# A change to a kernel

A Trainium2 kernel in raw Bass. Each change is traced through the code before it is run; then its result is given, and at the end why.

## The inputs

From the reference program:

~~~python
kernel_name = 'mk_seq_preln_d1_jaxref_r8_9dc5e4'
~~~

The reference program's inputs, by name, type and shape:

~~~text
L0_attn_x: float32 [4, 1024, 128]
L0_attn_Wq: float32 [1024, 128]
L0_attn_Wk: float32 [1024, 128]
L0_attn_Wv: float32 [1024, 128]
L0_attn_Wo: float32 [128, 1024]
L0_attn_bo: float32 [128]
L0_ffn_w_gate: float32 [352, 128]
L0_ffn_w_up: float32 [352, 128]
L0_ffn_w_down: float32 [128, 352]
~~~

## The kernel

This version passes the check below. Parts that the changes do not touch are left out, as marked.

~~~python
import math
from contextlib import ExitStack
import concourse.bass as bass
from concourse import mybir
F32 = mybir.dt.float32
F32R = mybir.dt.float32r
BF16 = mybir.dt.bfloat16
F16 = mybir.dt.float16
U32 = mybir.dt.uint32
ALU = mybir.AluOpType
ACT = mybir.ActivationFunctionType
AX = mybir.AxisListType
P = 128
B, N, DIM = 4, 1024, 128
HEADS, DH = 16, 64
FF = 352
PAIRS = HEADS // 2
NPAIR = B * PAIRS
TILES = B * N // P
TB = N // P
HALF = N // 2
JT = N // P
IT = HALF // P
SLOTS = JT
QB = 16
FFC = [(0, 128), (128, 128), (256, 96)]
SCALE = float(DH) ** -0.5
LN_EPS = 1e-5
SM_EPS = 1e-10
LIFT = 64.0
MAX_UNIT = 1024.0
TINY = 2.0 ** -126
EPS_LIFTED = SM_EPS * math.exp(SCALE * LIFT)
VC = 1 + DH
MAGIC_HALF = 1.5 * 2.0 ** 22
EXPONENT = 0x7F800000
MB, X0, X1 = range(3)
JOBS = [("m", X1, (0, 1), (0, 2), (0, 2)), ("k0", X0, (0, 1), (0, 2), (0, 2)), ("k1", MB, (0, 2), (0, 3), (0, 3)),
        ("q0", X0, (0, 5), (0, 6), (0, 6)), ("t0", X1, (0, 6), (0, 7), None),
        ("m", X1, (1, 1), (1, 2), (1, 2)), ("o0", X0, (1, 1), None, (1, 2)), ("q1", MB, (1, 2), (1, 3), (1, 3)),
        ("t1", X0, (1, 5), (1, 6), None), ("x", MB, (1, 5), (1, 6), None),
        ("g0", MB, (1, 7), (2, 0), (2, 2)), ("h0", MB, (1, 7), (2, 0), None), ("w2", MB, (1, 7), (2, 0), None),
        ("m", X1, (2, 1), (2, 2), (2, 2)), ("o1", X0, (2, 1), None, (2, 2)),
        ("h1", MB, (2, 3), (2, 4), None), ("w0", MB, (2, 3), (2, 4), None),
        ("u0", X1, (2, 5), None, (2, 6)), ("n0", X0, (2, 5), (2, 6), (2, 6)),
        ("g1", MB, (2, 7), (3, 0), (3, 2)), ("d", MB, (2, 6), None, (2, 7)), ("w1", MB, (2, 7), (3, 0), None),
        ("m", X1, (3, 1), (3, 2), (3, 2)), ("u1", X0, (3, 1), None, (3, 2)), ("v0", MB, (3, 3), (3, 4), (3, 4)),
        ("v1", X0, (3, 5), (3, 6), (3, 6)), ("n1", X1, (3, 5), (3, 6), (3, 6))]
ON_PE, ON_ACT, ON_DVE = 2, 3, 4
AT_ROOT, AT_STATS, AT_NORM = (2, 0), (2, 0), (2, 3)
AT_X, AT_X_END = ((2, 6), (3, 2), (3, 4), (3, 6)), ((0, 0), (1, 0))
AT_H_BEGIN, AT_H = ((3, 6),), ((0, 0), (0, 4), (1, 0), (1, 4), (1, 6))
AT_LN_STATS, AT_LN_MEAN, AT_LN = ((1, 0), (1, 4)), (1, 6), ((1, 2), (1, 4), (2, 0), (2, 2))
AT_W = ((1, 0), (1, 0), (1, 4), (1, 6), (1, 6), (1, 6))
AT_W2 = ((2, 2), (2, 2), (2, 4), (2, 6), (2, 6), (2, 6))
W_QUANT = ((5, AT_W), (7, AT_W2), (8, AT_W))
AT_W_LIFT = {AT_W: (1, 5), AT_W2: (2, 5)}
AT_X_LIFT, AT_H_LIFT = (3, 5), (0, 5)
FIRST_FFN = PAIRS + 1
EARLY = (B - 1) * TB
TWOS = EARLY // 2
VALUES = {1: ((0, 0),), 2: ((0, 1),), 3: ((0, 2),), 4: ((1, 0),), 5: ((0, 3),), 6: ((1, 1),), 7: ((1, 2), (1, 3))}
W_TURNS = ((1, 0), (0, 0), (2, 0), (2, 1), (1, 1), (0, 1))
def wait(eng, sem, n):
    if isinstance(n, int) and n <= 0:
        return
    eng.wait_ge(sem, n)
def flags(r):
    return 2 <= r <= NPAIR + 1, 1 <= r <= NPAIR, r < NPAIR
def ffn_two(r, stage):
    at = r - FIRST_FFN - stage
    return at // 2 if at >= 0 and at % 2 == 0 and at // 2 < TWOS else None
def runs(r, n):
    prev, cur, nxt = flags(r)
    name = JOBS[n][0][0]
    if name in "qkv":
        return nxt
    if name in "to":
        return prev
    if name in "xgu":
        return ffn_two(r, 1) is not None
    if name in "hd":
        return ffn_two(r, 2) is not None
    if name == "n":
        return 2 <= r <= 2 * (B - 1) and r % 2 == 0
    if name == "w":
        return r == W_QUANT[int(JOBS[n][0][1])][0]
    return cur if JOBS[n][ON_PE][0] < 3 else nxt
def job_before(r, n):
    for back in range(2):
        if r - back < 0:
            return None
        for m in reversed(range(n if back == 0 else len(JOBS))):
            if JOBS[m][1] == JOBS[n][1] and runs(r - back, m):
                return m, back
    return None
def job_ready(g, r, n):
    def of(r, last=len(JOBS)):
        return sum(1 for m in range(last) if JOBS[m][1] == JOBS[n][1] and runs(r, m))
    return sum(of(a) for a in range(r)) + of(r) * (g - r) + of(r, n + 1)
def has_max(r, k):
    prev, cur, nxt = flags(r)
    return cur if k < 2 else nxt
def job_ahead(r, k, s, bank):
    for back in range(2):
        places = [(JOBS[m][ON_PE], m) for m in range(len(JOBS)) if r >= back and JOBS[m][1] == bank and runs(r - back, m)
                  and (back or JOBS[m][ON_PE] < (k, s))]
        if places:
            place, m = max(places)
            return m, back, (r - back, *place)
    return None
def maxima_ahead(r, k, s):
    for back in range(r + 1):
        for a in reversed(range(8)):
            at = (a // 2, 4 * (a % 2))
            if (back or at <= (k, s)) and has_max(r - back, at[0]):
                return 4 * (4 * (r - back - 1) + at[0] + 2) + 2 * (a % 2), (r - back, *at)
    return None
def jobs_at(engine, r, k, s):
    return [n for n, job in enumerate(JOBS) if job[engine] == (k, s) and runs(r, n)]
def build(nc, x, wq, wk, wv, wo, bo, w_gate, w_up, w_down, out):
    with ExitStack() as ctx:
        def sb(name, shape, dt=F32):
            return ctx.enter_context(nc.sbuf_tensor(name, shape, dt))
        def psum(name, shape):
            return ctx.enter_context(nc.psum_tensor(name, shape, F32))
        def sem(name):
            return ctx.enter_context(nc.semaphore(name))
        ident = sb("ident", [P, P])
        x2 = sb("x2", [P, B, TB, DIM])
        xT = [sb(f"xT_{part}", [P, B, N], F16) for part in ("high", "low")]
        xn = sb("xn", [P, TB, DIM])
        bo_b = sb("bo_b", [P, DIM])
        eps = sb("ln_eps", [P, TB])
        half = sb("minus_half", [P, TB])
        minus = sb("minus_one", [P, TB])
        nmr = sb("minus_mean_rstd", [P, TB])
        var_eps = sb("var_eps", [P, TB])
        stats = sb("stats", [P, TB, 6])
        mv = sb("mv", [P, TB, 2])
        rstd = sb("rstd", [P, TB])
        q_hl = [sb(f"q_hl{n}", [P, N], F16) for n in range(4)]
        q_hm = [sb(f"q_hm{n}", [P, N], F16) for n in range(4)]
        k_hh = [sb(f"k_hh{n}", [P, N], F16) for n in range(4)]
        k_l1 = [sb(f"k_l1{n}", [P, N], F16) for n in range(4)]
        q_parts = [sb(f"q_{part}", [P, N], F16) for part in ("high", "low")]
        k_parts = [sb(f"k_{part}", [P, N], F16) for part in ("high", "low")]
        w_scale = sb("w_scale", [P, 3, PAIRS])
        qk_scale = sb("qk_scale", [P, PAIRS])
        head_top = sb("head_top", [PAIRS, 2])
        head_diag = sb("head_diag", [PAIRS, 2, PAIRS])
        ones_8 = sb("ones_8", [PAIRS, P])
        exp_scale = sb("exp_scale", [P, 2, PAIRS])
        k_inv = sb("k_inv", [P, PAIRS])
        k_scale = sb("k_scale", [P, PAIRS])
        lift = sb("lift", [P, 1])
        w_inv = sb("w_inv", [P, 3, PAIRS])
        wT = [sb(f"wT_{part}", [P, 3, PAIRS, P], F16) for part in ("high", "low")]
        wo_s = sb("wo_s", [P, PAIRS, DIM])
# ... lines 160 to 176 left out
        mb = [psum("mb", [P, 512]), sm_banks[2], sm_banks[3]]
# ... lines 178 to 187 left out
        s_wt = sem("w_turned")
# ... lines 189 to 200 left out
        s_hi = sem("hi_made")
        s_lo = sem("lo_made")
        s_dqh = [sem(f"q_high_placed{h}") for h in range(2)]
        s_dql = [sem(f"q_low_placed{h}") for h in range(2)]
# ... lines 205 to 214 left out
        s_mh = sem("max_row_high_made")
        s_mr = sem("max_row_low_made")
        s_md = [sem(f"max_rows_placed{n}") for n in range(2)]
        s_pv = sem("pv_done")
# ... lines 219 to 225 left out
        s_out = sem("out_written")
        w_banks = [st[0], st[1], st[0], st[1], ob, mb[MB]]
        ffn = Ffn(nc, sb, sem, st, sm_banks[0:2], sm_banks[2:4], [ob, mb[MB]], probs, p_low, xn,
                  (stats, mv, var_eps, rstd), (eps, half, minus))
        def output_of(g, q, k):
            pq, pk = (q, k - 2) if k >= 2 else (1 - q, k + 2)
            return 4 * (g - 1) + k - 2, pq, pk // 2, (pk % 2) * IT
        def taken(m, g):
            name, unit = JOBS[m][0], JOBS[m][ON_PE][0]
            c = int(name[1:] or 0)
            if name[0] in "qk":
                return s_lo, 4 * g + (0 if name[0] == "k" else 2) + c + 1
            if name[0] == "v":
                return s_v, 2 * g + c + 1
# ... lines 240 to 249 left out
            if name[0] in ffn.taken:
                return ffn.taken[name[0]], 2 * ffn_two(g, 2 if name[0] == "h" else 1) + c + 1
            return s_mr, 4 * (g - 1) + unit + 2
        x_t = x.rearrange("b (t p) d -> p b t d", p=P)
        out_t = out.rearrange("b (t p) d -> p (b t) d", p=P)
        block = ctx.enter_context(nc.Block())
        def rounds(eng, body):
            def alone(r):
                body(r, r, (r + 1) % 2)
            for r in range(NPAIR + 2):
                alone(r)
        @block.sync
        def _(sp):
# ... lines 263 to 270 left out
            def round_(g, r, q):
                prev, cur, nxt = flags(r)
                def place_max(k):
                    head, half = (k + 1) // 2 % 2, (k + 1) % 2
                    n, u = 2 * (q if k < 3 else 1 - q) + head, (k + 1) % 2
                    wait(sp, s_mr, 4 * (g - 1) + k + 2)
                    for part, rows in enumerate((m_high, m_low)):
                        sp.dma_start(q_hm[n][part:part + 1, half * HALF:(half + 1) * HALF]
                                     .rearrange("a (t i) -> a t i", t=IT), rows[u][:, :]).then_inc(s_md[u], 16)
# ... lines 280 to 283 left out
                if nxt:
                    n = 2 * (1 - q)
                    wait(sp, s_hi, 4 * g + 2)
                    for h in range(2):
                        high = k_parts[0][h * DH:(h + 1) * DH, :]
                        sp.dma_start(k_hh[n + h][0:DH, :], high).then_inc(s_dkh[h], 16)
                        sp.dma_start(k_hh[n + h][DH:P, :], high).then_inc(s_dkh[h], 16)
                    wait(sp, s_lo, 4 * g + 2)
                    for h in range(2):
                        sp.dma_start(k_l1[n + h][DH:P, :], k_parts[1][h * DH:(h + 1) * DH, :]).then_inc(s_dkl[h], 16)
                if cur:
                    place_max(1)
                if nxt:
                    wait(sp, s_hi, 4 * g + 4)
                    for h in range(2):
                        high = q_parts[0][h * DH:(h + 1) * DH, :]
                        sp.dma_start(q_hl[n + h][0:DH, :], high).then_inc(s_dqh[h], 16)
                        if r:
                            sp.dma_start(q_hm[n + h][DH:P, :], high).then_inc(s_dqh[h], 16)
                    wait(sp, s_lo, 4 * g + 4)
                    for h in range(2):
                        sp.dma_start(q_hl[n + h][DH:P, :], q_parts[1][h * DH:(h + 1) * DH, :]).then_inc(s_dql[h], 16)
                if cur:
                    place_max(2)
                if ffn_two(r, 2) is not None:
                    ffn.store(sp, out_t, s_out, x2, ffn_two(r, 2))
                if nxt:
                    place_max(3)
            rounds(sp, round_)
            ffn.sync(sp, out_t, s_out, x2)
        @block.gpsimd
        def _(pool):
            pool.memset(half[:, :], -0.5).then_inc(s_hf, 1)
            pool.memset(minus[:, :], -1.0).then_inc(s_hf, 1)
            pool.memset(eps[:, :], LN_EPS).then_inc(s_hf, 1)
            pool.memset(ident[:, :], 0.0).then_inc(s_id, 1)
            pool.wait_ge(s_id, 1)
            pool.affine_select(out=ident[:, :], in_=ident[:, :], compare_op=ALU.not_equal, fill=1.0,
                               base=0, pattern=[[-1, P]], channel_multiplier=1).then_inc(s_id, 1)
            for n in range(4):
                pool.memset(k_l1[n][0:DH, :].bitcast(F32), 0.0).then_inc(s_kz, 1)
            for n in range(4):
                pool.memset(q_hm[n][0:DH, :].bitcast(F32), 0.0).then_inc(s_qz, 1)
            ffn.constants(pool)
            pool.wait_ge(s_hf, 3)
            def root(b):
                pool.wait_ge(s_dl, 3 * b + 3)
                pool.tensor_tensor(var_eps[:, :], mv[:, :, 1], eps[:, :], ALU.add).then_inc(s_rs, 1)
                pool.wait_ge(s_rs, 4 * b + 1)
                pool.tensor_tensor(rstd[:, :], var_eps[:, :], half[:, :], ALU.pow).then_inc(s_rs, 1)
                pool.tensor_tensor(nmr[:, :], mv[:, :, 0], minus[:, :], ALU.mult).then_inc(s_rs, 1)
                pool.wait_ge(s_rs, 4 * b + 3)
                pool.tensor_tensor(nmr[:, :], nmr[:, :], rstd[:, :], ALU.mult).then_inc(s_rs, 1)
            def bias(b):
                pool.wait_ge(s_xn, 4 * (b + 1))
                pool.tensor_tensor(x2[:, b, :, :], x2[:, b, :, :],
                                   bo_b[:, :].unsqueeze(1).to_broadcast([P, TB, DIM]), ALU.add).then_inc(s_bo, 1)
            root(0)
            def scale_w(m, a, b):
                return pool.tensor_tensor(w_raw[:, m, a:b, :], w_raw[:, m, a:b, :],
                                          w_inv[:, m, a:b].unsqueeze(2).to_broadcast([P, b - a, DIM]), ALU.mult)
            pool.wait_ge(s_vs, 5)
            scale_w(1, 0, 4).then_inc(s_kh, 1)
            scale_w(1, 4, 8).then_inc(s_ws[1], 1)
            pool.wait_ge(s_vs, 9)
            scale_w(2, 0, 8).then_inc(s_ws[2], 1)
            pool.wait_ge(s_wl[3], 16)
            pool.tensor_tensor(wo_s[:, :, :], wo_s[:, :, :], w_scale[:, 2, :].unsqueeze(2).to_broadcast([P, PAIRS, DIM]),
                               ALU.mult).then_inc(s_ws[3], 1)
            pool.wait_ge(s_kz, 4)
            for n in range(4):
                pool.memset(k_l1[n][0:2, :], MAX_UNIT).then_inc(s_k1, 1)
            pool.wait_ge(s_c, 16)
            bias(0)
            def round_(g, r, q):
                prev, cur, nxt = flags(r)
                for k in range(4):
                    for s in range(SLOTS):
                        if cur:
                            wait(pool, s_ex, 32 * (g - 1) + 8 * k + s + 1)
                            low_part(k % 2, s).then_inc(s_lp, 1)
                        if ffn_two(r, 0) is not None and (k, s) == AT_ROOT:
                            ffn.root(pool, ffn_two(r, 0))
                        if 1 <= r < 2 * B - 1 and r % 2 and (k, s) == AT_ROOT:
                            root((r + 1) // 2)
                        if 3 <= r < 2 * B and r % 2 and (k, s) == (3, SLOTS - 1):
                            bias(r // 2)
            def low_part(b, j):
                p = probs[b][:, j, :]
                return pool.tensor_tensor(p_low[b][:, j, :], p, p.bitcast(BF16)[:, 1::2], ALU.subtract)
            rounds(pool, round_)
            ffn.gpsimd(pool)
        @block.tensor
        def _(pe):
            pe.wait_ge(s_id, 2)
            def turn_x(bank, b, c):
                pe.wait_ge(s_xn, 4 * b + 2 * c + 2)
                for t in range(4):
                    last = pe.transpose(bank[:, t * P:(t + 1) * P], xn[:, 4 * c + t, :], ident[:, :])
                return last
            def turn_w(m, h, bank):
                for a in range(4):
                    last = pe.transpose(bank[:, a * P:(a + 1) * P], w_raw[:, m, 4 * h + a, :], ident[:, :])
                last.then_inc(s_wt, 1)
            pe.wait_ge(s_ks, 1)
            pe.transpose(sm_banks[0][0:PAIRS, 0:P], qk_scale[:, :], ident[:, :]).then_inc(s_kt, 1)
            turn_x(mb[X0], 0, 0).then_inc(s_xt, 1)
            pe.wait_ge(s_kh, 1)
            turn_w(1, 0, st[0])
            turn_x(mb[MB], 0, 1).then_inc(s_xt, 1)
            pe.wait_ge(s_ks, 4)
            pe.matmul(sm_banks[0][:, P:P + 2 * PAIRS], ones_8[:, :], head_diag[:, :, :].rearrange("c h a -> c (h a)"),
                      start=True, stop=True).then_inc(s_kt, 1)
            pe.wait_ge(s_ws[0], 1)
            turn_w(0, 0, st[1])
            def turn_rest():
                pe.wait_ge(s_we, 2)
                pe.wait_ge(s_ws[2], 1)
                turn_w(2, 0, st[0])
                turn_w(2, 1, st[1])
                pe.wait_ge(s_ws[1], 1)
                turn_w(1, 1, ob)
                wait(pe, s_lo, 4)
                turn_w(0, 1, mb[MB])
            def of_pair(w, m, g):
                return w[:, m, bass.ds(g % PAIRS, 1), :].rearrange("p a n -> p (a n)")
            def of_batch(x, g, at, n):
                return x[:, bass.ds(g // PAIRS, 1), at:at + n].rearrange("p a n -> p (a n)")
            def job(name, g, r, q, n):
                bank = mb[JOBS[n][1]]
                c = int(name[1:] or 0)
                before = job_before(r, n)
                maxima = maxima_ahead(r, *JOBS[n][ON_PE]) if JOBS[n][1] != MB else None
                if maxima is not None and (before is None or maxima[1] > (r - before[1], *JOBS[before[0]][ON_PE])):
                    wait(pe, s_mx, maxima[0] + 1)
                elif before is not None:
                    wait(pe, *taken(before[0], g - before[1]))
                if r == 0 and name == "v0":
                    pe.wait_ge(s_we, 6)
                if r == 0 and name[0] in "kq":
                    pe.wait_ge(s_xe, c + 1)
                    pe.wait_ge(s_we, 1 + "kq".index(name[0]))
                if name[0] in "qk":
                    for w, a in ((0, 0), (0, 1), (1, 0)):
                        last = pe.matmul(bank[:, :], of_pair(wT[w], "qk".index(name[0]), g), of_batch(xT[a], g, c * HALF, HALF),
                                         start=(w == 0 and a == 0), stop=(w == 1))
                elif name[0] == "v":
                    for t in range(4):
                        for a, w in ((0, 0), (0, 1), (1, 0)):
                            last = pe.matmul(bank[:, t * P:(t + 1) * P], of_batch(xT[a], g, (4 * c + t) * P, P),
                                             of_pair(wT[w], 2, g), start=(w == 0 and a == 0), stop=(a == 1))
                elif name[0] == "t":
                    wait(pe, s_on, 8 * (g - 1) - 2 * (1 - c))
                    for t in range(4):
                        last = pe.transpose(bank[:, t * P:(t + 1) * P], o_n[1 - q][:, 4 * c + t, :], ident[:, :])
                elif name[0] == "o":
                    wait(pe, s_ot, 2 * (g - 2) + c + 1)
                    for t in range(4):
                        last = pe.matmul(bank[:, t * P:(t + 1) * P], oT[:, (4 * c + t) * P:(4 * c + t + 1) * P],
                                         wo_s[:, bass.ds((g - 2) % PAIRS, 1), :].rearrange("p a n -> p (a n)"),
                                         start=True, stop=True)
                elif name[0] == "n":
                    last = turn_x(bank, r // 2, c)
                elif name[0] == "w":
                    last = ffn.turn_weights(pe, bank, c, ident)
                elif name[0] in "xguhd":
                    last = ffn.job(pe, name[0], c, bank, ffn_two(r, 2 if name[0] in "hd" else 1), ident)
                else:
                    unit = JOBS[n][ON_PE][0]
                    wait(pe, s_mx, 4 * (4 * (g - 1) + unit + 2))
                    last = pe.transpose(bank[0:IT, 0:P], negm[(unit + 1) % 2][:, :], ident[:, :])
                last.then_inc(mb_ready[JOBS[n][1]], 1)
            def round_(g, r, q):
                prev, cur, nxt = flags(r)
                if r == 1:
                    pe.wait_ge(s_init, 4)
                    pe.wait_ge(s_k1, 4)
                    pe.wait_ge(s_ws[3], 1)
                for k in range(4):
                    head, half = k // 2, k % 2
                    unit = 4 * (g - 1) + k
                    def scores(d):
                        n = 2 * q + 1 if k < 2 else 2 * (1 - q)
                        h = n % 2
                        if k % 2 == 0 and d == 0:
                            wait(pe, s_dkh[h], 32 * (g + (1 if k else 0)))
                            wait(pe, s_dqh[h], 32 * (g + (1 if k else 0)))
                        earlier = maxima_ahead(r, k, 4 * d - 1)
                        for bank in (X0, X1):
                            last = job_ahead(r, k, 4 * d, bank)
                            if last is not None and (earlier is None or last[2] >= earlier[1]):
                                wait(pe, *taken(last[0], g - last[1]))
                        for a in range(2):
                            pair = 4 * (unit + 2) + 2 * d + a
                            wait(pe, s_mx, pair - 1)
                            t = half * IT + 2 * d + a
                            for h, q_rows in enumerate((q_hl[n], q_hm[n])):
                                rows = slice(h * DH, (h + 1) * DH)
                                last = pe.matmul(sm_banks[2 * (1 - a) + h], q_rows[rows, t * P:(t + 1) * P],
                                                 k_hh[n][rows, h * 512:(h + 1) * 512], start=True, stop=True)
                            last.then_inc(s_sm, 2)
                    for s in range(SLOTS):
                        slot = 8 * k + s
                        if has_max(r, k) and s % 4 == 0:
                            scores(s // 4)
                        if cur:
                            n = 2 * q + head
                            if s == 0:
                                wait(pe, s_md[k % 2], 32 * (2 * (g - 1) + k // 2 + 1))
                                if half == 0:
                                    wait(pe, s_dkl[head], 16 * g)
                                    wait(pe, s_dql[head], 16 * g)
                            wait(pe, s_ex, 32 * (g - 1) + slot - 1)
                            pe.matmul(st[s % 2][:, :], k_hh[n][:, s * P:(s + 1) * P],
                                      q_hl[n][:, half * HALF:(half + 1) * HALF], start=True, stop=False)
                            pe.matmul(st[s % 2][:, :], k_l1[n][:, s * P:(s + 1) * P],
                                      q_hm[n][:, half * HALF:(half + 1) * HALF], start=False, stop=True
                                      ).then_inc(s_st, 1)
                        if prev if k == 0 else cur:
                            pq, ph = (1 - q, 1) if k == 0 else (q, (k - 1) // 2)
                            for low, t in VALUES.get(s, ()):
                                if (low, t) == (0, 0):
                                    wait(pe, s_ob, unit - 1)
                                    wait(pe, s_ex, 8 * unit)
                                    if k == 1:
                                        wait(pe, s_v, 2 * g)
                                if (low, t) == (1, 0):
                                    wait(pe, s_lp, JT * unit)
# ... lines 512 to 537 left out
        def _(act):
            def high_x(b, c, bank):
                nc.scalar.activation(xT[0][:, b, c * HALF:(c + 1) * HALF], bank[:, :], ACT.Copy).then_inc(s_xh, 1)
            def high_w(n):
                m, h = W_TURNS[n]
                act.wait_ge(s_wt, n + 1)
                nc.scalar.activation(wT[0][:, m, 4 * h:4 * h + 4, :].rearrange("p a n -> p (a n)"), w_banks[n][:, :],
                                     ACT.Copy).then_inc(s_wh, 1)
# ... lines 546 to 549 left out
            act.wait_ge(s_xt, 1)
            high_x(0, 0, mb[X0])
            high_w(0)
            act.wait_ge(s_xt, 2)
            high_x(0, 1, mb[MB])
            high_w(1)
            def take(name, g, r, q, m):
# ... lines 557 to 592 left out
            def normed(b, c):
                act.wait_ge(s_rs, 4 * b + 4)
                if c == 0:
                    wait(act, s_xe, 2 * b)
                for t in range(2 * c, 2 * c + 2):
                    last = nc.scalar.activation(xn[:, t, :], x2[:, b, t, :], ACT.Identity, bias=nmr[:, t:t + 1],
                                                scale=rstd[:, t:t + 1])
                last.then_inc(s_xn, 1)
            def out_taken(g, q, k):
                at = output_of(g, q, k)[0]
                wait(act, s_pv, at + 1)
                nc.scalar.activation(o_raw[k % 2][:, :, :].rearrange("p t n -> p (t n)"), ob[:, 0:IT * VC], ACT.Copy
                                     ).then_inc(s_ob, 1)
            def round_(g, r, q):
                prev, cur, nxt = flags(r)
                for k in range(4):
                    unit = 4 * (g - 1) + k
                    for s in range(SLOTS):
                        if s == 0 and (prev if k < 2 else cur):
                            out_taken(g, q, k)
                        if 2 <= r <= 2 * (B - 1) and r % 2 == 0 and (k, s) in AT_LN:
                            normed(r // 2, AT_LN.index((k, s)))
                        ffn.beside_scalar(act, r, (k, s))
                        if ffn_two(r, 0) is not None and (k, s) == AT_NORM:
                            ffn.normed(act, x2, ffn_two(r, 0))
                        for n in jobs_at(ON_ACT, r, k, s):
# ... lines 619 to 635 left out
            def scaled(g, q, k, first):
                at, pq, head, tile = output_of(g, q, k)
                wait(act, s_nr, at + 1)
                for t in range(first, first + 2):
                    last = nc.scalar.activation(o_n[pq][:, tile + t, head * DH:(head + 1) * DH], o_raw[k % 2][:, t, 1:VC],
                                                ACT.Copy, scale=rden[:, k % 2, t:t + 1])
                last.then_inc(s_on, 1)
# ... lines 643 to 645 left out
        def _(dve):
            def ln_stats(b, c):
                if c == 0:
                    dve.wait_ge(s_x[b], 16)
                    wait(dve, s_dl, 3 * b)
                for t in range(4 * c, 4 * c + 4):
                    last = nc.vector.bn_stats(stats[:, t, :], x2[:, b, t, :])
                last.then_inc(s_dl, 1)
            def ln_mean(b):
                dve.wait_ge(s_dl, 3 * b + 2)
                wait(dve, s_xn, 4 * b)
                for t in range(TB):
                    last = nc.vector.bn_aggr(mv[:, t, :], stats[:, t, :])
                last.then_inc(s_dl, 1)
            def ln(b, c):
                if c == 0:
                    dve.wait_ge(s_rs, 2)
                for t in range(2 * c, 2 * c + 2):
                    last = nc.vector.tensor_scalar(xn[:, t, :], x2[:, b, t, :], mv[:, t, 0:1], rstd[:, t:t + 1],
                                                   ALU.subtract, ALU.mult)
                last.then_inc(s_xn, 1)
            def low_x(b, c, bank):
                high = xT[0][:, b, c * HALF:(c + 1) * HALF]
                dve.wait_ge(s_xh, 2 * b + c + 1)
                nc.vector.tensor_tensor(xT[1][:, b, c * HALF:(c + 1) * HALF], bank[:, :], high, ALU.subtract
                                        ).then_inc(s_xe, 1)
# ... lines 672 to 678 left out
            def top(m):
                dve.wait_ge(s_wl[m], 16)
                nc.vector.tensor_reduce(w_inv[:, m, :], w_raw[:, m, :, :], AX.X, ALU.max, apply_absolute_value=True
                                        ).then_inc(s_vs, 1)
# ... lines 683 to 696 left out
            def head_tops():
                dve.wait_ge(s_kt, 1)
                nc.vector.tensor_reduce(head_top[:, :], sm_banks[0][0:PAIRS, 0:P].rearrange("a (h d) -> a h d", h=2),
                                        AX.X, ALU.max).then_inc(s_ks, 1)
                dve.wait_ge(s_ks, 2)
                nc.vector.tensor_scalar(head_top[:, :], head_top[:, :], TINY, None, ALU.max).then_inc(s_ks, 1)
                dve.wait_ge(s_ks, 3)
                nc.vector.tensor_tensor(head_diag[:, :, :], ident[0:PAIRS, 0:PAIRS].unsqueeze(1).to_broadcast([PAIRS, 2, PAIRS]),
                                        head_top[:, :].unsqueeze(2).to_broadcast([PAIRS, 2, PAIRS]), ALU.mult).then_inc(s_ks, 1)
            def head_scales():
                dve.wait_ge(s_kt, 2)
                tops = sm_banks[0][:, P:P + 2 * PAIRS].rearrange("p (h a) -> p h a", h=2)
                nc.vector.tensor_scalar(exp_scale[:, :, :], tops, SCALE, None, ALU.mult).then_inc(s_ks, 1)
                for h in range(2):
                    rows = slice(h * DH, (h + 1) * DH)
                    nc.vector.reciprocal(k_inv[rows, :], tops[rows, h, :]).then_inc(s_ks, 1)
                dve.wait_ge(s_ks, 7)
                nc.vector.tensor_tensor(k_scale[:, :], qk_scale[:, :], k_inv[:, :], ALU.mult).then_inc(s_ks, 1)
            def low_w(n):
                m, h = W_TURNS[n]
                dve.wait_ge(s_wh, n + 1)
                nc.vector.tensor_tensor(wT[1][:, m, 4 * h:4 * h + 4, :].rearrange("p a n -> p (a n)"), w_banks[n][:, :],
                                        wT[0][:, m, 4 * h:4 * h + 4, :].rearrange("p a n -> p (a n)"), ALU.subtract
                                        ).then_inc(s_we, 1)
            dve.wait_ge(s_id, 2)
            head_tops()
            low_x(0, 0, mb[X0])
            low_w(0)
            head_scales()
            low_x(0, 1, mb[MB])
            low_w(1)
            top(2)
            scales(2, 3, 6)
            def take(name, g, r, q, m):
                bank, c = mb[JOBS[m][1]], int(name[1:] or 0)
                cols = slice(c * HALF, (c + 1) * HALF)
                if name[0] == "q":
                    wait(dve, s_hi, 4 * g + 2 + c + 1)
                    for h in range(2 * (1 - c)):
                        wait(dve, s_dql[h], 16 * g)
                    nc.vector.tensor_tensor(q_parts[1][:, cols], bank[:, :], q_parts[0][:, cols], ALU.subtract
                                            ).then_inc(s_lo, 1)
                elif name[0] == "k":
                    wait(dve, s_hi, 4 * g + c + 1)
                    for h in range(2 * (1 - c)):
                        wait(dve, s_dkl[h], 16 * g)
                    nc.vector.scalar_tensor_tensor(out=k_parts[1][:, cols], in0=bank[:, :],
                                                   scalar=k_scale[:, g % PAIRS:g % PAIRS + 1], in1=k_parts[0][:, cols],
                                                   op0=ALU.mult, op1=ALU.subtract).then_inc(s_lo, 1)
                elif name[0] == "m":
                    u, number = (JOBS[m][ON_PE][0] + 1) % 2, 4 * (g - 1) + JOBS[m][ON_PE][0] + 2
                    wait(dve, s_mh, number)
                    nc.vector.scalar_tensor_tensor(out=m_low[u][:, :], in0=bank[0:IT, 0:P], scalar=1.0 / MAX_UNIT,
                                                   in1=m_high[u][:, :], op0=ALU.mult, op1=ALU.subtract).then_inc(s_mr, 1)
                elif name[0] == "v":
                    part = v[1 - q][:, 4 * c:4 * c + 4, :, :]
                    wait(dve, s_vh, 2 * g + c + 1)
                    nc.vector.tensor_tensor(part[:, :, :, 2 + DH:2 + 2 * DH], bank[:, :].rearrange("p (t h d) -> p t h d", t=4, h=2),
                                            part[:, :, :, 2:2 + DH], ALU.subtract).then_inc(s_v, 1)
                elif name[0] == "n":
                    low_x(r // 2, c, bank)
                elif name[0] in "gud":
                    wait(dve, mb_ready[JOBS[m][1]], job_ready(g, r, m))
                    ffn.take_vector(dve, name[0], c, bank, x2, ffn_two(r, 2 if name == "d" else 1))
                elif name[0] == "o":
                    dst = x2[:, bass.ds((g - 2) // PAIRS, 1), 4 * c:4 * c + 4, :].rearrange("p a t d -> p (a t d)")
                    wait(dve, mb_ready[JOBS[m][1]], job_ready(g, r, m))
                    if r <= 2 or r == FIRST_FFN:
                        dve.wait_ge(s_bo, 1 if r <= 2 else B)
                    wait(dve, s_x2, 2 * (g - 2) + c)
                    nc.vector.tensor_tensor(dst, dst, bank[:, :], ALU.add).then_inc(s_x2, 1)
            def reciprocals(g, q, k):
                at = output_of(g, q, k)[0]
                wait(dve, s_ob, at + 1)
                nc.vector.tensor_scalar(den[:, k % 2, :], o_raw[k % 2][:, :, 0], EPS_LIFTED, None, ALU.add).then_inc(s_dn, 1)
                wait(dve, s_dn, at + 1)
                nc.vector.reciprocal(rden[:, k % 2, :], den[:, k % 2, :]).then_inc(s_nr, 1)
            def round_(g, r, q):
                prev, cur, nxt = flags(r)
                for k in range(4):
                    unit = 4 * (g - 1) + k
                    for s in range(SLOTS):
                        if has_max(r, k) and s % 4 < 2:
                            pair = 4 * (unit + 2) + 2 * (s // 4) + s % 4
                            wait(dve, s_sm, 2 * (pair + 1))
                            banks = sm[:, 2 * (1 - s % 4):2 * (1 - s % 4) + 2, :]
                            nc.vector.tensor_reduce(negm[k % 2][:, pair % 4:pair % 4 + 1], banks.rearrange("p a n -> p (a n)"),
                                                    AX.X, ALU.max, negate=True).then_inc(s_mx, 1)
                        if s == 0 and (prev if k < 2 else cur):
                            reciprocals(g, q, k)
                        for n in jobs_at(ON_DVE, r, k, s):
                            take(JOBS[n][0], g, r, q, n)
                        if r == 0 and (k, s) == (3, 3):
                            for n in range(2, 6):
                                low_w(n)
                        if 1 <= r < 2 * B - 1 and r % 2:
                            if (k, s) in AT_LN_STATS:
                                ln_stats((r + 1) // 2, AT_LN_STATS.index((k, s)))
                            if (k, s) == AT_LN_MEAN:
                                ln_mean((r + 1) // 2)
                        for n, (at, places) in enumerate(W_QUANT):
                            for part, place in enumerate(places):
                                if r == at and (k, s) == place:
                                    ffn.quant_weights(dve, n, part)
                        ffn.beside_vector(dve, x2, r, (k, s))
                        if r == NPAIR + 1:
                            if (k, s) == (1, 5):
                                dve.wait_ge(s_x2, 2 * NPAIR - 1)
                                ffn.late_stats(dve, x2, 0)
                            if (k, s) == (2, 3):
                                dve.wait_ge(s_x2, 2 * NPAIR)
                                ffn.late_stats(dve, x2, 1)
                                dve.wait_ge(s_pv, 4 * NPAIR)
                                ffn.late_x(dve, x2, 0)
                            if (k, s) == (3, 1):
                                ffn.late_x(dve, x2, 1)
            rounds(dve, round_)
            ffn.vector(dve, x2)
ALL_BUT_LAST = -1
class Ffn:
    STEPS = 10
    LATE = (TILES - EARLY) // 2
    def __init__(self, nc, sb, sem, st, sm, ob, mb, probs, p_low, xn, ln_small, ln_consts):
        self.nc = nc
        self.gate, self.up, self.turn, self.down = st, sm, ob, mb
        self.wgu = sb("wgu", [P, 6, DIM])
        self.wd = sb("wd", [P, FF])
        self.wguT = sb("wguT", [P, 2, FF])
        self.wdT = sb("wdT", [P, 3, DIM])
        self.eps, self.half, self.minus = ln_consts
        self.spare = sb("spare", [P, 1])
        w = 2 * FF
        small = sb("q_small", [P, 3, 2 * FF // QB])
        self.small = (small[:, 0, :], small[:, 1, :], small[:, 2, :],
                      sb("qv", [P, w])[:, :], sb("qw", [P, w])[:, :])
        self.st1 = sb("stats1", [P, 2, 6])
        self.mv1 = sb("mv1", [P, 2, 2])
        self.ve1 = sb("var_eps1", [P, 2])
        self.rs1 = sb("rstd1", [P, 2])
        self.nm1 = sb("minus_mean_rstd1", [P, 2])
        flat, at = xn[:, :, :].rearrange("p t d -> p (t d)"), FF
        self.th = flat[:, 0:FF]
        self.xq, self.xqT1 = flat[:, at:at + 2 * DIM], flat[:, at + 2 * DIM:at + 4 * DIM]
        flat = self.wgu[:, :, :].rearrange("p c d -> p (c d)")
        self.ha = flat[:, 0:FF]
        self.hq = sb("hidden", [P, 2 * FF])
        self.hT1 = sb("hiddenT", [P, 2, 3, P])
        nb = 2 * FF // QB
        small = self.wd[:, 0:4 * nb].rearrange("p (a n) -> p a n", a=4)
        flat = probs[0][:, :, :].rearrange("p a b -> p (a b)")
        self.big = [(small[:, 0, :], small[:, 2 + n, :], small[:, 1, :],
                     flat[:, n * 2 * FF:(n + 1) * 2 * FF], flat[:, 2 * N:2 * N + 2 * FF]) for n in range(2)]
        self.xqT = flat[:, 3 * N:4 * N]
        flat = probs[1][:, :, :].rearrange("p a b -> p (a b)")
        self.sg, self.ga, *self.h = (flat[:, n * 2 * FF:(n + 1) * 2 * FF].rearrange("p (t n) -> p t n", t=2)
                                     for n in range(4))
        self.hT = flat[:, 3 * N:3 * N + 2 * 3 * P].rearrange("p (t c n) -> p t c n", t=2, c=3)
        flat = p_low[0][:, :, :].rearrange("p a b -> p (a b)").bitcast(F32)
        self.xn = flat[:, 0:N].rearrange("p (t d) -> p t d", t=TB)
        self.g2 = flat[:, N:N + 2 * FF].rearrange("p (t n) -> p t n", t=2)
        self.xc = [self.xqT[:, n * 2 * P:(n + 1) * 2 * P] for n in range(self.LATE)]
        self.st8, self.mv8, self.ve8, self.rs8 = ln_small
        self.s_wz = sem("w_zeroed")
        self.s_wl = sem("ffn_w_loaded")
        self.s_q = sem("quant_step")
        self.s_we = sem("wT_made")
        self.s_st = sem("ln2_stats_step")
        self.s_rt = sem("ln2_root_step")
        self.s_xn = sem("ln2_done")
        self.s_xqT = sem("xqT1_made")
        self.s_th = sem("tanh_made")
        self.s_ha = sem("gate_taken")
        self.s_hm = sem("hidden_made")
        self.s_hT = sem("hT1_made")
        self.s_fin = sem("tile_final")
        self.taken = {"x": self.s_xqT, "g": self.s_ha, "u": self.s_hm, "h": self.s_hT, "d": self.s_fin}
        self.s_xt = sem("late_x_turned")
        self.s_xe = sem("late_xT_made")
        self.s_gu = sem("late_gate_up_ready")
        self.s_si = sem("late_tanh_made")
        self.s_lg = sem("late_gate_taken")
        self.s_h = sem("late_hidden_made")
        self.s_ht = sem("late_h_turned")
        self.s_he = sem("late_hT_made")
        self.s_dn = sem("late_down_ready")
        self.s_lq = sem("late_quantised")
        self.s_lf = sem("late_tile_final")
    def load(self, sp, w_gate, w_up, w_down):
        sp.wait_ge(self.s_wz, 1)
        for n, w in enumerate((w_gate, w_up)):
            sp.dma_start(self.wgu[:, 3 * n:3 * n + 2, :], w[0:2 * P, :].rearrange("(c p) d -> p c d", p=P)
                         ).then_inc(self.s_wl, 16)
            sp.dma_start(self.wgu[0:FF - 2 * P, 3 * n + 2, :], w[2 * P:FF, :]).then_inc(self.s_wl, 16)
        sp.dma_start(self.wd[:, :], w_down).then_inc(self.s_wl, 16)
    def constants(self, pool):
        pool.memset(self.wgu[:, :, :], 0.0).then_inc(self.s_wz, 1)
    def quant(self, dve, scratch, data, width, at, part=None):
        nc, q = self.nc, self.s_q
        nb = width // QB
        amax, scale, inv = (a[:, 0:nb] for a in scratch[0:3])
        v, w = (a[:, 0:width] for a in scratch[3:5])
        def blocks(a):
            return a.rearrange("p (n k) -> p n k", k=QB)
        def spread(a):
            return a.unsqueeze(2).to_broadcast([P, nb, QB])
        if part in (ALL_BUT_LAST, 0):
            nc.vector.tensor_reduce(amax, blocks(data), AX.X, ALU.max, apply_absolute_value=True).then_inc(q, 1)
            dve.wait_ge(q, at + 1)
            nc.vector.tensor_scalar(scale, amax, 1.0 / 6.0, 1e-12, ALU.mult, ALU.max).then_inc(q, 1)
        if part in (ALL_BUT_LAST, 1):
            dve.wait_ge(q, at + 2)
            nc.vector.tensor_scalar(inv, scale, 1.0 + 2.0 ** -23, None, ALU.mult).then_inc(q, 1)
            dve.wait_ge(q, at + 3)
            nc.vector.reciprocal(inv, inv).then_inc(q, 1)
            dve.wait_ge(q, at + 4)
# ... lines 912 to 932 left out
    def lift_steps(self, act, width, at):
        w = self.small[4][:, 0:width]
        act.wait_ge(self.s_q, at + 6)
        self.nc.scalar.activation(w, w, ACT.Copy, scale=MAGIC_HALF).then_inc(self.s_q, 1)
# ... lines 937 to 946 left out
    def quant_weights(self, dve, n, part):
        if n == 0 and part == 0:
            dve.wait_ge(self.s_wl, 16 * 5)
        if part == 0:
            wait(dve, self.s_q, self.STEPS * n)
        w = self.wd[:, :] if n == 2 else self.wgu[:, 3 * n:3 * n + 3, :].rearrange("p c d -> p (c d)")
        self.quant(dve, self.small, w, FF if n == 2 else 3 * DIM, self.STEPS * n, part)
    def turn_weights(self, pe, bank, n, ident):
        pe.wait_ge(self.s_q, self.STEPS * (n + 1))
        for c, (at, m) in enumerate(FFC):
            if n == 2:
                last = pe.transpose(bank[0:m, c * P:(c + 1) * P], self.wd[:, at:at + m], ident[:, :])
            else:
                last = pe.transpose(bank[:, at:at + m], self.wgu[0:m, 3 * n + c, :], ident[0:m, 0:m])
        return last
    def take_weights(self, bank, n):
        nc = self.nc
        if n == 2:
            for c, (at, m) in enumerate(FFC):
                last = nc.scalar.activation(self.wdT[0:m, c, :], bank[0:m, c * P:(c + 1) * P], ACT.Copy)
        else:
            last = nc.scalar.activation(self.wguT[:, n, :], bank[:, 0:FF], ACT.Copy)
        last.then_inc(self.s_we, 1)
    def two(self, x2, n):
        return x2[:, :, :, :].rearrange("p b t d -> p (b t) d")[:, 2 * n:2 * n + 2, :]
    def steps(self, n, hidden):
        return self.STEPS * (3 + hidden) + 2 * self.STEPS * n
    def beside_vector(self, dve, x2, r, here):
        nc = self.nc
        n = ffn_two(r, 1)
        if n is not None:
            for part, place in enumerate(AT_X_END):
                if here == place:
                    self.quant(dve, self.small, self.xq[:, :], 2 * DIM, self.steps(n, False), part + 4)
            for part, place in enumerate(AT_H_BEGIN):
                if here == place:
                    if part == 0:
                        dve.wait_ge(self.s_hm, 2 * n + 2)
                    self.quant(dve, self.small, self.hq[:, :], 2 * FF, self.steps(n, True), part)
        n = ffn_two(r, 2)
        if n is not None:
            for part, place in enumerate(AT_H):
                if here == place:
                    self.quant(dve, self.small, self.hq[:, :], 2 * FF, self.steps(n, True), part + 1)
        n = ffn_two(r, 0)
        if n is not None:
            x = self.two(x2, n)
            if here == AT_STATS:
                for t in range(2):
                    last = nc.vector.bn_stats(self.st1[:, t, :], x[:, t, :])
                last.then_inc(self.s_st, 1)
                dve.wait_ge(self.s_st, 2 * n + 1)
                nc.vector.memset(self.spare[:, :], 0.0)
                for t in range(2):
                    last = nc.vector.bn_aggr(self.mv1[:, t, :], self.st1[:, t, :])
                last.then_inc(self.s_st, 1)
            for part, place in enumerate(AT_X):
                if here == place:
                    if part == 0:
                        dve.wait_ge(self.s_xn, n + 1)
                    self.quant(dve, self.small, self.xq[:, :], 2 * DIM, self.steps(n, False), part)
    def root(self, pool, n):
        pool.wait_ge(self.s_st, 2 * n + 2)
        pool.tensor_tensor(self.ve1[:, :], self.mv1[:, :, 1], self.eps[:, 0:2], ALU.add).then_inc(self.s_rt, 1)
        pool.wait_ge(self.s_rt, 4 * n + 1)
        pool.tensor_tensor(self.rs1[:, :], self.ve1[:, :], self.half[:, 0:2], ALU.pow).then_inc(self.s_rt, 1)
        pool.tensor_tensor(self.nm1[:, :], self.mv1[:, :, 0], self.minus[:, 0:2], ALU.mult).then_inc(self.s_rt, 1)
        pool.wait_ge(self.s_rt, 4 * n + 3)
        pool.tensor_tensor(self.nm1[:, :], self.nm1[:, :], self.rs1[:, :], ALU.mult).then_inc(self.s_rt, 1)
    def normed(self, act, x2, n):
        x = self.two(x2, n)
        act.wait_ge(self.s_rt, 4 * n + 4)
        for t in range(2):
            last = self.nc.scalar.activation(self.xq[:, t * DIM:(t + 1) * DIM], x[:, t, :], ACT.Identity,
                                             bias=self.nm1[:, t:t + 1], scale=self.rs1[:, t:t + 1])
        last.then_inc(self.s_xn, 1)
# ... lines 1023 to 1067 left out
    def store(self, sp, out_t, s_out, x2, n):
        sp.wait_ge(self.s_fin, n + 1)
        sp.dma_start(out_t[:, 2 * n:2 * n + 2, :], self.two(x2, n)).then_inc(s_out, 16)
    def sync(self, sp, out_t, s_out, x2):
        for i in range(self.LATE):
            sp.wait_ge(self.s_lf, 2 * i + 2)
            sp.dma_start(out_t[:, EARLY + 2 * i:EARLY + 2 * i + 2, :], x2[:, B - 1, 2 * i:2 * i + 2, :]).then_inc(s_out, 16)
        sp.wait_ge(s_out, 16 * (TWOS + self.LATE))
    def late_q(self, j):
        return self.STEPS * (3 + 2 * TWOS) + (self.STEPS - 1) * j
    def late_data(self, j):
        if j < 2:
            return self.xn[:, 4 * j:4 * j + 4, :].rearrange("p t d -> p (t d)"), HALF
        return self.h[j % 2][:, :, :].rearrange("p t n -> p (t n)"), 2 * FF
    def end(self, eng, j):
        data, width = self.late_data(j)
        nb = width // QB
        eng.wait_ge(self.s_q, self.late_q(j + 1))
        eng.tensor_tensor(data.rearrange("p (n k) -> p n k", k=QB),
                          self.big[j % 2][3][:, 0:width].rearrange("p (n k) -> p n k", k=QB),
                          self.big[j % 2][1][:, 0:nb].unsqueeze(2).to_broadcast([P, nb, QB]), ALU.mult
                          ).then_inc(self.s_lq, 1)
    def gpsimd(self, pool):
        def root(c):
            n = 4 * TWOS + 2 * c
            tiles = slice(4 * c, 4 * c + 4)
            pool.wait_ge(self.s_st, 2 * TWOS + 2 * c + 2)
            pool.tensor_tensor(self.ve8[:, tiles], self.mv8[:, tiles, 1], self.eps[:, tiles], ALU.add).then_inc(self.s_rt, 1)
            pool.wait_ge(self.s_rt, n + 1)
            pool.tensor_tensor(self.rs8[:, tiles], self.ve8[:, tiles], self.half[:, tiles], ALU.pow).then_inc(self.s_rt, 1)
        def gate(i):
            for t in range(2):
                pool.wait_ge(self.s_si, 6 * i + 3 * t + 3)
                pool.tensor_tensor(self.ga[:, t, :], self.sg[:, t, :], self.g2[:, t, :], ALU.mult).then_inc(self.s_lg, 1)
# ... lines 1102 to 1112 left out
        def turn_x(c):
            pe.wait_ge(self.s_lq, c + 1)
            for t in range(4):
                last = pe.transpose(self.turn[c][:, t * P:(t + 1) * P], self.xn[:, 4 * c + t, :], ident[:, :])
            last.then_inc(self.s_xt, 1)
        def gate_up(i):
            pe.wait_ge(self.s_xe, i // 2 + 1)
            for t in range(2):
                wait(pe, self.s_h, 2 * (i - 1) + t + 1)
                x_t = self.xc[i][:, t * P:(t + 1) * P]
                pe.matmul(self.gate[t][:, 0:FF], x_t, self.wguT[:, 0, :], start=True, stop=True)
                pe.matmul(self.up[t][:, 0:FF], x_t, self.wguT[:, 1, :], start=True, stop=True).then_inc(self.s_gu, 1)
# ... lines 1125 to 1147 left out
        def copy_x(c):
            act.wait_ge(self.s_xt, c + 1)
            nc.scalar.activation(self.xqT[:, c * HALF:(c + 1) * HALF], self.turn[c][:, :], ACT.Copy).then_inc(self.s_xe, 1)
        def tanh(i):
            for t in range(2):
                act.wait_ge(self.s_gu, 2 * i + t + 1)
                wait(act, self.s_lg, 2 * i)
                nc.scalar.activation(self.sg[:, t, :], self.gate[t][:, 0:FF], ACT.Tanh, scale=0.5).then_inc(self.s_si, 1)
                nc.scalar.activation(self.g2[:, t, :], self.gate[t][:, 0:FF], ACT.Copy, scale=0.5).then_inc(self.s_si, 1)
                act.wait_ge(self.s_si, 6 * i + 3 * t + 1)
                nc.scalar.activation(self.sg[:, t, :], self.sg[:, t, :], ACT.Copy, bias=1.0).then_inc(self.s_si, 1)
# ... lines 1159 to 1170 left out
    def late_stats(self, dve, x2, c):
        nc = self.nc
        tiles = range(4 * c, 4 * c + 4)
        for t in tiles:
            last = nc.vector.bn_stats(self.st8[:, t, :], x2[:, B - 1, t, :])
        last.then_inc(self.s_st, 1)
        dve.wait_ge(self.s_st, 2 * TWOS + 2 * c + 1)
        for t in tiles:
            last = nc.vector.bn_aggr(self.mv8[:, t, :], self.st8[:, t, :])
        last.then_inc(self.s_st, 1)
# ... lines 1181 to 1191 left out
        def add(i):
            for t in range(2):
                dve.wait_ge(self.s_dn, 2 * i + t + 1)
                dst = x2[:, B - 1, 2 * i + t, :]
                nc.vector.tensor_tensor(dst, dst, self.down[t][:, 0:DIM], ALU.add).then_inc(self.s_lf, 1)
# ... lines 1197 to 1211 left out
def kernel(L0_attn_x, L0_attn_Wq, L0_attn_Wk, L0_attn_Wv, L0_attn_Wo, L0_attn_bo, L0_ffn_w_gate, L0_ffn_w_up,
# ... lines 1213 to 1228 left out
    aps = [nc.dram_tensor(n, a.shape, mybir.dt.from_np(a.dtype), kind="ExternalInput").ap() for n, a in arrays.items()]
    out = nc.dram_tensor("out", (B, N, DIM), F32, kind="ExternalOutput").ap()
# ... lines 1231 to 1233 left out
~~~

## The check

Each version is built for the chip and then run in the instruction-level simulator with its race detector on. The run must end, and the outputs must be finite and agree with the reference within bounds. A version can fail by a data race, a semaphore race, a deadlock, NaN or inf, wrong values, a read of memory that it has not written, or a refusal by the build. The simulator fills memory that was never written with NaN and refuses most reads of bytes that still belong to an earlier tile. The race detector takes semaphore waits and drains, with what follows from them, as order. Queue order serves between TensorE's matmuls and transposes, except in the row-tile case below; on another engine it does not order a compute instruction's write after an earlier compute instruction's read, whatever the distance. It also counts as data races, when nothing orders them, two engines on one PSUM bank and 32-partition quadrant, reads included; two matmuls from different row tiles of one tiling mode into one bank and quadrant; and two Pool instructions in which different Q7 cores both read or both write the same 16 partitions, the cores being counted from each operand's start partition. A wait on an engine's compute instruction covers its earlier compute instructions. Most reads of SBUF or PSUM bytes last written under another tensor's name are refused, padding included.

## Change 1, to the kernel above

~~~diff
--- before.py
+++ after.py
@@ -35,23 +35,22 @@
 MAGIC_HALF = 1.5 * 2.0 ** 22
 EXPONENT = 0x7F800000
 MB, X0, X1 = range(3)
-JOBS = [("m", X1, (0, 1), (0, 2), (0, 2)), ("k0", X0, (0, 1), (0, 2), (0, 2)), ("k1", MB, (0, 2), (0, 3), (0, 3)),
-        ("q0", X0, (0, 5), (0, 6), (0, 6)), ("t0", X1, (0, 6), (0, 7), None),
-        ("m", X1, (1, 1), (1, 2), (1, 2)), ("o0", X0, (1, 1), None, (1, 2)), ("q1", MB, (1, 2), (1, 3), (1, 3)),
-        ("t1", X0, (1, 5), (1, 6), None), ("x", MB, (1, 5), (1, 6), None),
-        ("g0", MB, (1, 7), (2, 0), (2, 2)), ("h0", MB, (1, 7), (2, 0), None), ("w2", MB, (1, 7), (2, 0), None),
-        ("m", X1, (2, 1), (2, 2), (2, 2)), ("o1", X0, (2, 1), None, (2, 2)),
-        ("h1", MB, (2, 3), (2, 4), None), ("w0", MB, (2, 3), (2, 4), None),
-        ("u0", X1, (2, 5), None, (2, 6)), ("n0", X0, (2, 5), (2, 6), (2, 6)),
-        ("g1", MB, (2, 7), (3, 0), (3, 2)), ("d", MB, (2, 6), None, (2, 7)), ("w1", MB, (2, 7), (3, 0), None),
-        ("m", X1, (3, 1), (3, 2), (3, 2)), ("u1", X0, (3, 1), None, (3, 2)), ("v0", MB, (3, 3), (3, 4), (3, 4)),
-        ("v1", X0, (3, 5), (3, 6), (3, 6)), ("n1", X1, (3, 5), (3, 6), (3, 6))]
+JOBS = [("m", MB, (0, 0), (0, 1), (0, 0)), ("k0", X0, (0, 1), (0, 2), (0, 2)), ("k1", MB, (0, 2), (0, 3), (0, 3)),
+        ("q0", MB, (0, 4), (0, 5), (0, 5)), ("q1", X0, (0, 5), (0, 6), (0, 6)),
+        ("m", MB, (1, 0), (1, 1), (1, 0)), ("t0", X1, (1, 1), (1, 2), None), ("x", MB, (1, 3), (1, 4), None),
+        ("o0", X0, (1, 5), None, (1, 6)), ("t1", X1, (1, 5), (1, 6), None), ("h0", MB, (1, 6), (1, 7), None),
+        ("m", MB, (2, 0), (2, 1), (2, 0)), ("g0", X0, (2, 1), (2, 2), (2, 2)), ("h1", X1, (2, 1), (2, 2), None),
+        ("w0", X1, (2, 1), (2, 2), None), ("w2", X1, (2, 1), (2, 2), None), ("u0", X1, (2, 2), None, (2, 3)),
+        ("o1", MB, (2, 3), None, (2, 4)), ("d", X0, (2, 5), None, (2, 6)), ("n0", X0, (2, 5), (2, 6), (2, 6)),
+        ("m", MB, (3, 0), (3, 1), (3, 0)), ("g1", X0, (3, 1), (3, 2), (3, 2)), ("w1", X1, (3, 1), (3, 2), None),
+        ("n1", X1, (3, 1), (3, 2), (3, 2)), ("u1", X1, (3, 2), None, (3, 3)), ("v0", MB, (3, 3), (3, 4), (3, 4)),
+        ("v1", X0, (3, 5), (3, 6), (3, 6))]
 ON_PE, ON_ACT, ON_DVE = 2, 3, 4
-AT_ROOT, AT_STATS, AT_NORM = (2, 0), (2, 0), (2, 3)
-AT_X, AT_X_END = ((2, 6), (3, 2), (3, 4), (3, 6)), ((0, 0), (1, 0))
-AT_H_BEGIN, AT_H = ((3, 6),), ((0, 0), (0, 4), (1, 0), (1, 4), (1, 6))
-AT_LN_STATS, AT_LN_MEAN, AT_LN = ((1, 0), (1, 4)), (1, 6), ((1, 2), (1, 4), (2, 0), (2, 2))
-AT_W = ((1, 0), (1, 0), (1, 4), (1, 6), (1, 6), (1, 6))
+AT_ROOT, AT_STATS, AT_NORM = (2, 3), (2, 2), (2, 5)
+AT_X, AT_X_END = ((2, 7), (3, 2), (3, 3), (3, 6)), ((0, 2), (0, 6))
+AT_H_BEGIN, AT_H = ((3, 6),), ((0, 2), (0, 3), (0, 6), (1, 2), (1, 3))
+AT_LN_STATS, AT_LN_MEAN, AT_LN = ((1, 2), (1, 6)), (1, 7), ((1, 2), (1, 4), (2, 0), (2, 2))
+AT_W = ((1, 2), (1, 2), (1, 4), (1, 6), (1, 6), (1, 6))
 AT_W2 = ((2, 2), (2, 2), (2, 4), (2, 6), (2, 6), (2, 6))
 W_QUANT = ((5, AT_W), (7, AT_W2), (8, AT_W))
 AT_W_LIFT = {AT_W: (1, 5), AT_W2: (2, 5)}
@@ -800,10 +799,10 @@
                                     ffn.quant_weights(dve, n, part)
                         ffn.beside_vector(dve, x2, r, (k, s))
                         if r == NPAIR + 1:
-                            if (k, s) == (1, 5):
+                            if (k, s) == (1, 7):
                                 dve.wait_ge(s_x2, 2 * NPAIR - 1)
                                 ffn.late_stats(dve, x2, 0)
-                            if (k, s) == (2, 3):
+                            if (k, s) == (2, 5):
                                 dve.wait_ge(s_x2, 2 * NPAIR)
                                 ffn.late_stats(dve, x2, 1)
                                 dve.wait_ge(s_pv, 4 * NPAIR)
~~~

### Trace

1. The diff, hunk by hunk.
- `JOBS`: every "m" moves from X1 at `(k,1)`, `(k,2)`, `(k,2)` to MB with PE `(k,0)`, ACT `(k,1)`, DVE `(k,0)`. Both q0 and q1 move. The t, o, x, g, u, h, w, d, n jobs move among MB, X0 and X1.
- `AT_ROOT`, `AT_STATS`, `AT_NORM`, `AT_X`, `AT_X_END`, `AT_H`, `AT_LN_STATS`, `AT_LN_MEAN`, `AT_W`: slots of the vector, scalar and Pool side work move.
- `late_stats` in round 17 moves from `(1,5)` to `(1,7)` and from `(2,3)` to `(2,5)`.

2. Does list order equal PE order on each bank, as `job_before` and `job_ready` assume?
- MB: m(0,0), k1(0,2), q0(0,4), m(1,0), x(1,3), h0(1,6), m(2,0), o1(2,3), m(3,0), v0(3,3).
- X0: k0(0,1), q1(0,5), o0(1,5), g0(2,1), d(2,5), n0(2,5), g1(3,1), v1(3,5).
- X1: t0(1,1), t1(1,5), h1, w0, w2(2,1), u0(2,2), w1, n1(3,1), u1(3,2).
All ascend, so the counts match.

3. DVE takes m at `(k,0)` while ACT makes its high part at `(k,1)`. Does this lock?
- DVE at `(k,0)` first does the even pair's `tensor_reduce`, then `reciprocals`, then the take with `wait(dve, s_mh, number)`.
- ACT before `(k,1)` needs the exp of slot 0. PE issues that after `scores(0)`, whose second wait is `s_mx >= pair - 1`. At k=1 of round 1 the unit is 1, the pairs are 12 and 13, and the waits are 11 and 12. Both are met by pairs up to 11, before DVE `(1,0)`.
- `scaled` waits on `s_nr`, which `reciprocals` raises before the take.
- PE's X0 and X1 jobs at `(k,1)` wait `maxima[0] + 1`, which is the even pair done by DVE before its take.
No cycle shows in the printed lines.

4. Are m's own inputs ready at `(k,0)`? The job waits `s_mx >= 4 * (4 * (g - 1) + unit + 2)`. For round 0, unit 3, that is 4, meaning pairs 0 to 3, the maxima of k=2, which DVE ends at `(2,5)`. It reads `negm[(3+1)%2] = negm[0]`. The next writer of negm[0] waits for `s_sm` from later PE scores, which follow the transpose. This closes.

5. Do the semaphores fed by the q and k jobs still mean what they say? `s_lo` is raised at DVE `(0,2)`, `(0,3)`, `(0,5)`, `(0,6)` for k0, k1, q0, q1. This is the order that `4 * g + (0 or 2) + c + 1` names.

6. The FFN steps. X goes `(2,7)`, `(3,2)`, `(3,3)`, lift `(3,5)`, `(3,6)`, `(0,2)`, `(0,6)`, then job x at `(1,3)`. H goes `(3,6)`, `(0,2)`, `(0,3)`, lift `(0,5)`, `(0,6)`, `(1,2)`, `(1,3)`, then h0 at `(1,6)`. The lift falls between the right parts. The H begin waits `s_hm >= 2n + 2`, and u1 is taken at `(3,3)`, earlier. This part closes as far as printed; `beside_scalar` is left out.

7. MB has a user outside `JOBS`. `w_banks = [st[0], st[1], st[0], st[1], ob, mb[MB]]`, and `turn_rest` ends with `wait(pe, s_lo, 4)` and `turn_w(0, 1, mb[MB])`. Its readers are `high_w(5)` on ACT, and on DVE `low_w(5)`, which runs at r == 0, `(3,3)`, through `for n in range(2, 6)`. Is this span free of other MB jobs in round 0?
- The call site of `turn_rest` is left out. The wait for `s_lo` 4 needs q1, issued by PE in `(0,5)`, and v0 at `(3,3)` waits `pe.wait_ge(s_we, 6)`. So the call lies between those places in PE's order.
- In the old table MB in round 0 had k1, q1 and then v0, since "m" was on X1. The `s_we` 6 wait of v0 freed the bank.
- In the new table `runs(0, m at unit 3)` gives `nxt`, which is True. So a transpose into `mb[MB][0:4, 0:128]` is issued at `(3,0)` of round 0.

8. What orders that transpose with the turned weights? For MB `maxima` is None. `job_before(0, m3)` skips o1 (prev False), m2, m1 (cur False), x and h0, and finds q0. The wait is `s_lo >= 3`. Then comes `s_mx >= 4`. The `s_we` 6 wait belongs only to `name == "v0"`.

9. Case one: `turn_rest` precedes m on PE. The transpose overwrites rows 0 to 3, columns 0 to 127 of MB. DVE takes m at `(3,0)`, before `low_w(5)` at `(3,3)`, so `low_w(5)` necessarily comes after the overwrite. PE's write waits for no `s_wh` of turn 6 either. Once overwritten, the low part of Wq's pair 4 on four partitions would be the maxima less the high part. Neither `s_lo` 3 nor `s_mx` 4 follows those reads, since DVE's pairs of k=2 end at `(2,5)`.

10. Case two: `turn_rest` follows m. `turn_w(0, 1, mb[MB])` then waits `s_we` 2, `s_ws` and `s_lo` 4, all independent of m. No printed wait covers ACT's read of m or DVE's `m_low` read, whose sign is `s_mr`. On PE only v0 waits that, and v0 comes later. PE writes the bank with ACT and DVE reads unordered. The Trainium skill's PSUM page says engines on one bank and quadrant must be kept apart by semaphores. Both places of the call give a fault; the unseen line decides only which.

11. Remaining places. The root wait `s_dl >= 3b + 3` is met by DVE `(1,7)` before Pool's `(2,3)`. In round 17 the late stats wait `s_x2` 31 and 32; o0 is taken at `(1,6)` before `(1,7)`, and o1 at `(2,4)` before `(2,5)`. Both close.

12. Weighing. No cycle was found that would stop the run before round 0's third unit. The clash on mb[MB] between the m transpose of round 0 and the sixth weight turn stands on either placement. Wrong values may lie behind it, but the conflict on the bank comes first. The forecast is a data race on PSUM.

Verdict before the run: it fails with a data race (chance of passing: 6 in 100).

### Result

The version failed with a data race.

~~~text
PsumBankConflict: PSUM bank conflict (core 0): Activation READ(mb) and the earlier PE WRITE(mb) both use PSUM bank 7, partitions 0-31, and nothing orders them: the earlier instruction is PE instruction #59 and engine Activation is only synchronized with PE instructions through #43.
Prior Instruction I-3320 :  PE Matmult out=[dt.float32@mb_set+384:[[512, 128], [1, 128]]] in=[dt.float32@ident_set:[[128, 128], [1, 128]], dt.float32@probs0_set+896:[[4096, 128], [1, 128]]] start_tensor_calc=True stop_tensor_calc=True is_transpose=True tile_size=(128, 128) tile_position=(0, 0)  update:S[w_turned]++1
Current Instruction I-24319 : ACT Activation wait:S[mb_ready0]>=3 out=[dt.float16@m_high0_set:[[128, 4], [1, 128]]] in=[dt.float32@mb_set:[[512, 4], [1, 128]], 0, 0.0009765625, 0] func=ActivationFunctionType.Copy  update:S[max_row_high_made]++1
~~~

## Trying a fix

Step 10 found this fault. PE #59 ends `turn_w(0, 1, mb[MB])`; ACT's `mb_ready0` 3 is k1, q0 and m, whose transpose is PE #43. `turn_rest` must wait for both readers: `s_mr` 1 covers DVE's read and, through `s_mh`, ACT's.

~~~diff
--- before.py
+++ after.py
@@ -404,4 +404,5 @@
                 turn_w(1, 1, ob)
                 wait(pe, s_lo, 4)
+                pe.wait_ge(s_mr, 1)
                 turn_w(0, 1, mb[MB])
             def of_pair(w, m, g):
~~~

In round 0 the number of m is 4 * (0 - 1) + 3 + 2 = 1, so the wait asks for exactly that take. A cycle would need ACT to wait for a later turn first, yet it was synchronized only through #43, and DVE's `low_w` calls come at (3,3), after the take. The main risk is a fault in later rounds, which the failed run never reached, above all in the left-out scalar lines. Passing is likelier than not. Chance of passing: 77 in 100.

The patched version failed with a data race.

~~~text
PsumBankConflict: PSUM bank conflict (core 0): PE WRITE(sm) and the earlier DVE READ(sm) both use PSUM bank 4, partitions 0-31, and nothing orders them: the earlier instruction is DVE instruction #1651 and engine PE is only synchronized with DVE instructions through #1650. Two engines may not access one 2048-byte PSUM bank within the same 32-partition quadrant at the same time, reads included and whether or not their bytes overlap (here partitions 0-127 on DVE and 0-127 on PE): the bank is one single-ported RAM per partition and the hardware does not arbitrate. On trn2 the NEFF runs to completion and NRT reports TRAINIUM_NC_ERROR_TYPE_PSUM_COLLISION (NRT_EXEC_COMPLETED_WITH_ERR, code 1004), a colliding read can return corrupted data and a colliding Activation or DVE write is mostly dropped; measured for every pairing of a PE write, an Activation read or write and a DVE read or write in one block, clean across quadrants and across banks. Order the two with a semaphore wait, or put them on different banks. (neuron-cc's scheduler fences such pairs, in a pass concourse does not run; Tile
~~~

### A second try, on top of the first

The first fault is gone; another one that it hid now shows. The message, cut after "Tile", has PE writing sm bank 4, likely `X0`, after DVE read #1651, with order only through #1650. `self.turn` is `sm_banks[2:4]`, so the late `turn_x(0)` writes `X0` after a wait for `s_lq` 1. That follows `late_x` 0, which DVE issues in round 33 at (2,5). Change 1 put "d" on `X0` with its take at (2,6), one place later, so the wait misses it; before, "d" used `MB`. The repair has to supply PE's wait for that take. `store` needs `s_fin` n + 1 and the last n is 11, hence `s_fin` 12, which is `TWOS`. In `turn_x` the wait also serves bank `X1`, whose "h1" read by ACT likely precedes "d" through `s_hT`.

~~~diff
--- before.py
+++ after.py
@@ -1112,4 +1112,5 @@
     def tensor(self, pe, ident):
         def turn_x(c):
+            pe.wait_ge(self.s_fin, TWOS)
             pe.wait_ge(self.s_lq, c + 1)
             for t in range(4):
~~~

The take of "d" for n = 11 raises `s_fin` to 12, and PE issues that job before the late turns, so the wait orders the read before the write and needs nothing from later PE work. The risk is that the left-out lines raise `s_fin` by another count, though the wait in `store` speaks for one per n, or that a further conflict lies in the late part. The run had already come to the last round, so a pass is likely. Chance of passing: 88 in 100.

The patched version passed the check.

The run confirms that both conflicts are gone; no chip ran the patched version. It cures them. The first try's flat "PE #43" rests on the left-out call of `turn_rest`, though the printed jobs recount to 43. The second try's bank map and `s_hT` order are guesses at left-out lines. The body of `late_x`, the call that raises `s_lq` and the take of "d" are left out too; that #1651 is that take rests on the printed slots and on the pass with `s_fin`. The first late turn now follows the last take of "d", as their shared bank requires. Delaying `late_x` 0 past (2,6) would also serve.

## Why change 1 failed

Two engines' uses of one PSUM bank and quadrant need an order: a wait that names the last user, or one that follows from it, whichever table or helper issued that use. The rule comes from the messages, and the Trainium skill's PSUM page states it for silicon.

Before the change, "m" was on X1 and MB's previous user at the turn was q1, which `s_lo` 4 covers. Moving q1 to X0 and "m" to MB left that wait naming a job of another bank.

In the last round, the late turn relies on `s_lq`, which covers DVE's work only through `late_x`. Before the change X0's last DVE reader there was o1 at (2,2), ahead of `late_x` 0 at (2,3), and DVE's order carried the wait to it. With "d" on X0, its take comes after `late_x` 0, so `s_lq` does not cover it; `s_fin` does.

A chip could be harmed (not run): by that page a collision raises an error and mostly returns wrong data to the reader, and a turn that lands first replaces the values still to be read.

The trace in hindsight. The forecast was right. Step 10, fed by steps 7 and 8, decided it, and the first message settles the open order in favour of its case: a turn ahead of m would have been covered by `mb_ready0>=3`. Step 9's case did not occur, though it was offered only as conditional, since the call site of `turn_rest` was left out.

The trace missed the second fault. Step 7 looked for users outside `JOBS` on MB alone, and step 11 checked the late part for `s_x2` only, not for the late turns' use of X0 after "d".

Recounted: `s_lo` 3 and 4, `s_mx` 4, pairs 12 and 13 hold. Two numbers are false: `NPAIR` is `B * PAIRS` = 32, so `r == NPAIR + 1` is round 33, not the round 17 of steps 1 and 11, and the waits on `s_x2` in step 11 are 63 and 64, not 31 and 32. Step 11's conclusion on those waits stands, since o0 and o1 of round 33 raise `s_x2` to 63 and 64 before those places. Step 1 is also wrong that all the jobs it lists move among the banks: n0 keeps its bank and places, and x, h0, o0, t0, u0 and n1 keep their banks and change places only. The patched version keeps every slot that the change moved.

To carry over. When a job table moves a job to another PSUM bank, list that bank's users outside the table, also at the start and at the end of the kernel, here among others `w_banks`, `turn_rest` and the late `turn_x`. Check that their waits, directly or through what they follow, cover the new last user and not only the former one.
